# A change to a kernel

A Trainium2 kernel in Tile for eight cores. Each change is traced through the code before it is run; then its result is given, and at the end why.

## The inputs

From the reference program:

~~~python
kernel_name = 'mk_adj_resnorm_d2_adj_r2_7e97f9'
_drawn_inputs = setup_float32
def setup_float32(seed: int=0):
    np.random.seed(seed)
    _w = jnp.asarray
    def _rec_inputs():
        import jax
        import jax.numpy as jnp
        _gk = jax.random.key(0)
        x = -0.000929 + 1 * jax.random.normal(jax.random.fold_in(_gk, 1), (8192, 64), jnp.float32)
        _w = (1.0 + jnp.arange(8192, dtype=jnp.float32)) ** (-0.5)
        _w = _w / _w.mean()
        _pij = jnp.clip(0.000244141 * _w[:, None] * _w[None, :], 0.0, 1.0)
        _a = jax.random.uniform(jax.random.fold_in(_gk, 2), (8192, 8192)) < _pij
        _af = _a.astype(jnp.float32)
        adj = _af
        return (x, adj)
    x, adj = _rec_inputs()
    def _L0_gnn_setup():
        import jax, jax.numpy as jnp
        import numpy as np
        N, D_IN, D_OUT = (8192, 64, 64)
        AVG_DEG = 32.0
        L2_EPS = 1e-12
        key = jax.random.key(0)
        kx, ka, kw, kb = jax.random.split(key, 4)
        X = jax.random.normal(kx, (N, D_IN), dtype=jnp.float32)
        adj = (jax.random.uniform(ka, (N, N)) < AVG_DEG / N).astype(jnp.float32)
        bound = 1.0 / np.sqrt(2 * D_IN)
        W = jax.random.uniform(kw, (2 * D_IN, D_OUT), dtype=jnp.float32, minval=-bound, maxval=bound)
        b = jax.random.uniform(kb, (D_OUT,), dtype=jnp.float32, minval=-bound, maxval=bound)
        return {'X': X, 'adj': adj, 'W': W, 'b': b}
    _L0_gnn_all = _L0_gnn_setup()
    _L0_gnn_in = {k: v for k, v in _L0_gnn_all.items() if k in ('W', 'b')}
    del _L0_gnn_all
    def _L1_gnn_setup():
        import jax, jax.numpy as jnp
        import numpy as np
        HOP = 2
        N = 8192
        HIDDEN = 64
        key = jax.random.key(0)
        k1, k2, k3 = jax.random.split(key, 3)
        user_embs = jax.random.normal(k1, (N, HIDDEN), dtype=jnp.float32)
        adj = jax.random.uniform(k2, (N, N), dtype=jnp.float32)
        limit = float(np.sqrt(6.0 / (2 * HIDDEN + HIDDEN)))
        W = jax.random.uniform(k3, (HOP, 2 * HIDDEN, HIDDEN), dtype=jnp.float32, minval=-limit, maxval=limit)
        return {'user_embs': user_embs, 'adj': adj, 'W': W}
    _L1_gnn_all = _L1_gnn_setup()
    _L1_gnn_in = {k: v for k, v in _L1_gnn_all.items() if k in ('W',)}
    del _L1_gnn_all
    return {'x': x, 'adj': adj, 'L0_gnn_W': _L0_gnn_in['W'], 'L0_gnn_b': _L0_gnn_in['b'], 'L1_gnn_W': _L1_gnn_in['W']}
def setup_float32(seed=0):
    import zlib
    import numpy as np
    out = dict(_drawn_inputs(seed))
    spreads = {}
    factors = {}
    for name, (base, spread) in spreads.items():
        noise = np.random.default_rng([zlib.crc32(name.encode()), seed]).standard_normal(out[name].shape)
        drawn = base * np.exp(spread * noise) if base else spread * noise
        out[name] = jnp.asarray(drawn.astype(out[name].dtype))
    for name, factor in factors.items():
        out[name] = (out[name] * factor).astype(out[name].dtype)
    return out
def setup_inputs():
    return {k: jnp.asarray(v).astype(jnp.bfloat16) for k, v in setup_float32(0).items()}
~~~

## The kernel

This version passes the check below.

~~~python
from concourse import mybir
import concourse.bass as bass
from concourse.masks import make_identity
F32 = mybir.dt.float32
BF = mybir.dt.bfloat16
I32 = mybir.dt.int32
ACT = mybir.ActivationFunctionType
OP = mybir.AluOpType
R = 8
C = 4
CH = 256
KT = 64
D = 64
def input_shard_spec():
    shard = ("core_a", "core_b", "hbm")
    return {"adj": (shard, None), "x": (shard, None)}
def kernel(tc, ins, outs):
    nc = tc.nc
    adj, x, out = ins["adj"], ins["x"], outs[0]
    W0, b0, W1 = ins["L0_gnn_W"], ins["L0_gnn_b"], ins["L1_gnn_W"]
    with (
        tc.sbuf_pool(name="big", bufs=1) as big,
        tc.sbuf_pool(name="stage", bufs=4) as stage,
        tc.sbuf_pool(name="wk", bufs=2) as wk,
        tc.psum_pool(name="ps", bufs=1) as ps,
    ):
        xo = big.tile([128, C, 2, D], BF, name="xo")
        nc.sync.dma_start(out=xo[:], in_=x[:, :].rearrange("(c p s) d -> p c (s d)", c=C, s=2))
        ident = big.tile([128, 128], BF, name="ident")
        make_identity(nc, ident[:])
        nhalf = big.tile([128, 2], F32, name="nhalf")
        nc.vector.memset(nhalf[:], -0.5)
        x0 = big.tile([128, R, C * 2 * D], BF, name="x0")
        x1b_ = big.tile([128, C, R, 2 * D], BF, name="x1r")
        x1r = [x1b_[:, c] for c in range(C)]
        x2b_ = x0[:].rearrange("p r f -> p (r f)").rearrange("p (c r f) -> p c r f", c=C, r=R)
        x2r = [x2b_[:, c] for c in range(C)]
        outr = x1r
        AT = [big.tile([128, KT, CH], BF, name=f"AT{c}") for c in range(C)]
        wst = big.tile([128, 6, D], BF, name="wst")
        bias = big.tile([128, D], BF, name="bias")
        wpad = big.tile([128, 2, 6, D], BF, name="wpad")
        nc.gpsimd.memset(wpad[:], 0.0)
        warm = big.tile([128, 2], F32, name="warm")
        eps = big.tile([128, 1], F32, name="eps")
        nc.vector.memset(eps[:], 1e-5)
        nc.scalar.activation(out=warm[:], in_=eps[:].broadcast_to([128, 2]), func=ACT.Sqrt)
        def weights():
            for h in range(2):
                nc.sync.dma_start(out=wst[64 * h : 64 * h + 64, 0:2, :], in_=W0[:, :].rearrange("(n p) d -> p n d", n=2))
                nc.sync.dma_start(out=wst[64 * h : 64 * h + 64, 2:6, :], in_=W1[:, :, :].rearrange("k (n p) d -> p (k n) d", n=2))
            nc.sync.dma_start(out=bias[:], in_=b0[:].partition_broadcast(128))
            for h in range(2):
                nc.vector.tensor_copy(out=wpad[64 * h : 64 * h + 64, h], in_=wst[64 * h : 64 * h + 64])
        w0t, w0b, w0a = wpad[:, :, 0], wpad[:, :, 1], wst[:, 1]
        w1a, w1x = [wst[:, 2], wst[:, 4]], [wpad[:, :, 3], wpad[:, :, 5]]
        groups = [list(range(8))]
        with tc.collective(
            replica_groups=groups,
            shared_outs=[x0[:], x1b_[:]],
            sems=1 + 3 * C,
        ) as cc:
            sems = list(cc.sems)
            def share(dst, src):
                s = sems.pop(0)
                n = cc.remote_dma_broadcast_einops(dst, src, remote_sem=s, repeat="R p f -> S p R f")
                cc.wait_inc(s, n, acquire=[dst])
            share(x0[:], xo[:].rearrange("p c s d -> p (c s d)"))
            def transposed(srcs, nm):
                t = ps.tile([128, len(srcs), 128], BF, name="tp", tag="epi")
                for k, src in enumerate(srcs):
                    for s in range(2):
                        nc.tensor.transpose(t[64 * s : 64 * s + 64, k, :], src[:, 64 * s : 64 * s + 64], ident[:])
                o = big.tile([128, len(srcs), 128], BF, name=nm)
                nc.vector.tensor_copy(out=o[:], in_=t[:])
                return [o[:, k, :] for k in range(len(srcs))]
            def rows(zp, terms):
                for s in range(2):
                    for k, (lhsT, rhs) in enumerate(terms(s)):
                        for h in range(2):
                            nc.tensor.matmul(
                                zp[64 * h : 64 * h + 64, s, :], lhsT=lhsT[:, 64 * h : 64 * h + 64], rhs=rhs,
                                start=k == 0, stop=k == len(terms(s)) - 1, skip_group_check=True,
                            )
            x1T, x2T, x1b = ([None] * C for _ in range(3))
            x1f = [big.tile([128, 2, D], F32, name=f"x1f{c}") for c in range(C)]
            def prelude():
                zp = ps.tile([128, C, 2, D], F32, name="zp", tag="epi")
                for c in range(C):
                    rows(zp[:, c], lambda s: [(xT[c], w0t[:, s, :])])
                z = big.tile([128, C, 2, D], F32, name="z0")
                nc.vector.tensor_tensor(
                    out=z[:].rearrange("p c s d -> p (c s) d"), in0=zp[:].rearrange("p c s d -> p (c s) d"),
                    in1=bias[:].unsqueeze(1).broadcast_to([128, 2 * C, D]), op=OP.add,
                )
                return [z[:, c] for c in range(C)]
            def rsqrt(dst, src, op, scalar):
                nc.vector.tensor_scalar(out=dst, in0=src, scalar1=scalar, scalar2=None, op0=op)
                nc.gpsimd.tensor_tensor(out=dst, in0=dst, in1=nhalf[:], op=OP.pow)
            def moments(v, fast):
                st = wk.tile([128, 2, 6], F32, name="st")
                mv = wk.tile([128, 2, 2], F32, name="mv")
                for s in range(2):
                    nc.vector.bn_stats(out=st[:, s, :], in_=v[:, s, :])
                for s in range(2):
                    nc.vector.bn_aggr(out=mv[:, s, :], in_=st[:, s, :])
                rs = wk.tile([128, 2], F32, name="rs")
                if fast:
                    nc.scalar.activation(out=rs[:], in_=mv[:, :, 1], func=ACT.Sqrt, bias=eps[:])
                    nc.vector.reciprocal(out=rs[:], in_=rs[:])
                else:
                    rsqrt(rs[:], mv[:, :, 1], OP.add, 1e-5)
                return mv, rs
            def normalise(eng, dst, v, mv, rs):
                for s in range(2):
                    eng.tensor_scalar(
                        out=dst[:, s, :], in0=v[:, s, :], scalar1=mv[:, s, 0:1], scalar2=rs[:, s : s + 1],
                        op0=OP.subtract, op1=OP.mult,
                    )
            dg = [big.tile([128, 2], F32, name=f"dg{c}") for c in range(C)]
            def evict0(agg):
                aT = wk.tile([128, CH], BF, name="aT")
                nc.scalar.copy(out=aT[:], in_=agg[:])
                return aT
            def epi_z(c, aT):
                zp = ps.tile([128, 2, D], F32, name="zq", tag="epi")
                rows(zp, lambda s: [(xT[c], w0b[:, s, :]), (aT[:, 128 * s : 128 * s + 128], w0a)])
                return zp
            def epi_a(c, zp):
                z = wk.tile([128, 2, D], F32, name="z")
                for s in range(2):
                    nc.vector.scalar_tensor_tensor(
                        out=z[:, s, :], in0=zp[:, s, :], scalar=dg[c][:, s : s + 1], in1=z0[c][:, s, :], op0=OP.mult, op1=OP.add
                    )
                rl = wk.tile([128, 2, D], F32, name="rl")
                sq = wk.tile([128, 2, D], F32, name="sq")
                ss = wk.tile([128, 2], F32, name="ss")
                for s in range(2):
                    nc.vector.scalar_tensor_tensor(
                        out=sq[:, s, :], in0=z[:, s, :], scalar=0.0, in1=z[:, s, :], op0=OP.max, op1=OP.mult,
                        accum_out=ss[:, s : s + 1],
                    )
                if c == C - 1:
                    nc.scalar.activation(out=ss[:], in_=ss[:], func=ACT.Sqrt)
                    nc.vector.tensor_scalar(out=ss[:], in0=ss[:], scalar1=1e-12, scalar2=None, op0=OP.max)
                    nc.vector.reciprocal(out=ss[:], in_=ss[:])
                else:
                    rsqrt(ss[:], ss[:], OP.max, 1e-24)
                nc.vector.tensor_scalar(out=rl[:], in0=z[:], scalar1=0.0, scalar2=None, op0=OP.max)
                return rl, ss
            def epi_b(c, rl, ss):
                v = wk.tile([128, 2, D], F32, name="v")
                for s in range(2):
                    nc.vector.scalar_tensor_tensor(
                        out=v[:, s, :], in0=rl[:, s, :], scalar=ss[:, s : s + 1], in1=xo[:, c, s, :], op0=OP.mult, op1=OP.add
                    )
                return v, *moments(v, c == C - 1)
            def epi_c(c, v, mv, rs):
                xb = big.tile([128, 2, D], BF, name=f"x1b{c}")
                normalise(nc.vector, xb, v, mv, rs)
                x1b[c] = xb[:].rearrange("p s d -> p (s d)")
                share(x1r[c], x1b[c])
                normalise(nc.gpsimd, x1f[c], v, mv, rs)
            def load(g):
                c, h = g // 4, g % 4
                a = stage.tile([128, 2, 2048], BF, name="a")
                rows = adj[CH * c : CH * c + CH, :].rearrange("(p b) n -> p b n", b=2)
                for k2 in range(2):
                    nc.sync.dma_start(
                        out=a[:, :, 1024 * k2 : 1024 * k2 + 1024],
                        in_=rows[:, :, 2048 * h + 1024 * k2 : 2048 * h + 1024 * k2 + 1024],
                    )
                return a
            def turn(g, a):
                c, kt0 = g // 4, (g % 4) * 16
                for k2 in range(2):
                    tq = [ps.tile([128, 8, 2, 64], BF, name=f"tq{k2}{h}") for h in range(2)]
                    for k in range(8):
                        col = k2 * 1024 + (k // 2) * 256 + k % 2
                        for b in range(2):
                            for h in range(2):
                                nc.tensor.transpose(
                                    tq[h][:, k, b, :],
                                    a[64 * h : 64 * h + 64, b, col : col + 255 : 2],
                                    ident[64 * h : 64 * h + 64, 64 * h : 64 * h + 64],
                                )
                    k0 = kt0 + k2 * 8
                    at = AT[c][:, k0 : k0 + 8, :].bitcast(I32).rearrange("p k (b h w) -> p k b h w", b=2, h=2)
                    nc.vector.tensor_copy(out=at[:, :, :, 0], in_=tq[0][:].bitcast(I32))
                    nc.scalar.copy(out=at[:, :, :, 1], in_=tq[1][:].bitcast(I32))
            def gather0(g, agg):
                c, kt0 = g // 4, (g % 4) * 16
                for kt in range(kt0, kt0 + 16):
                    r, j = kt // 8, kt % 8
                    hp = (kt % 2) * 64
                    nc.tensor.matmul(
                        agg[hp : hp + 64, :], lhsT=x0[:, r, j * D : (j + 1) * D], rhs=AT[c][:, kt, :],
                        start=kt < 2, stop=kt >= KT - 2, skip_group_check=True,
                    )
            SPLIT = [(1152, 384), (1024, 512), (896, 896), (896, 640)]
            dsum = [big.tile([128, 2, 9], F32, name=f"dsum{c}") for c in range(C)]
            dacc = [big.tile([128, 2, 256], F32, name=f"dacc{k}") for k in range(2)]
            junk = big.tile([128, 1152], BF, name="junk")
            junkv = big.tile([128, 512], BF, name="junkv")
            def pairsum(dst, in0, in1):
                nc.vector.scalar_tensor_tensor(
                    out=junkv[:, 0 : in0.shape[-1]], in0=in0, scalar=1.0, in1=in1, op0=OP.mult, op1=OP.add, accum_out=dst
                )
            def degrees(g, a, between=lambda: None):
                c, h = g // 4, g % 4
                da = dacc[c % 2]
                na, nv = SPLIT[h] if g < 4 * C - 1 else (1024, 1024)
                m, e = na + nv // 2, na + nv
                for b in range(2):
                    nc.scalar.activation(
                        out=junk[:, 0:na], in_=a[:, b, 0:na], func=ACT.Copy, accum_out=dsum[c][:, b, h : h + 1]
                    )
                    pairsum(dsum[c][:, b, 4 + h : 5 + h], a[:, b, na:m], a[:, b, m:e])
                    if b == 0:
                        between()
                parts = [a[:, :, k : k + 256] for k in range(e, 2048, 256)]
                if h > 0:
                    parts = [da[:]] + parts
                for part in parts[1:]:
                    nc.gpsimd.tensor_tensor(out=da[:], in0=parts[0], in1=part, op=OP.add)
                    parts[0] = da[:]
            def degree(c):
                da = dacc[c % 2]
                for b in range(2):
                    pairsum(dsum[c][:, b, 8:9], da[:, b, 0:128], da[:, b, 128:256])
                nc.vector.tensor_reduce(out=dg[c][:], in_=dsum[c][:], axis=mybir.AxisListType.X, op=OP.add)
                nc.vector.tensor_scalar(out=dg[c][:], in0=dg[c][:], scalar1=1.0, scalar2=1.0, op0=OP.add, op1=OP.max)
                nc.vector.reciprocal(out=dg[c][:], in_=dg[c][:])
            class Hop:
                def __init__(self, k, xr, tags):
                    self.acc = [ps.tile([128, 2, CH], F32, name=f"acc{k}{j}", tag=tags[j]) for j in range(2)]
                    self.xr, self.seen = xr, []
                def piece(self, cp, c, part=range(R)):
                    for r in part:
                        first = c % 2 not in [s % 2 for s in self.seen]
                        if r == R - 1:
                            self.seen.append(c)
                        for s in range(2):
                            hp = s * 64
                            nc.tensor.matmul(
                                self.acc[c % 2][hp : hp + 64, c // 2, :],
                                lhsT=self.xr[cp][:, r, s * D : (s + 1) * D],
                                rhs=AT[c][:, r * 8 + cp * 2 + s, :],
                                start=first and r == 0, stop=self.seen.count(c) == C,
                                skip_group_check=True,
                            )
                def evict(self, c):
                    aT = wk.tile([128, CH], BF, name="aT")
                    nc.scalar.copy(out=aT[:], in_=self.acc[c % 2][:, c // 2, :])
                    return aT
            def zed(c, k, aT, xTc):
                zp = ps.tile([128, 2, D], F32, name="zp", tag="epi")
                rows(zp, lambda s: [(xTc, w1x[k][:, s, :]), (aT[:, 128 * s : 128 * s + 128], w1a[k])])
                return zp
            lo, hi = range(4), range(4, 8)
            pieces = {
                8: [(0, 0)], 9: [(0, 1)], 11: [(0, 2, lo)], 12: [(0, 2, hi), (1, 0)], 13: [(1, 1)], 14: [(1, 2)],
            }
            hop1 = Hop(0, x1r, ["acc0", "acc1"])
            G = 4 * C
            engines = {mybir.EngineType.PE, mybir.EngineType.Pool, mybir.EngineType.DVE, mybir.EngineType.Activation}
            with tc.manual_schedule(engines=engines):
                state = None
                for g in range(G):
                    c, h = g // 4, g % 4
                    a = load(g)
                    if g == 1:
                        weights()
                        agg = ps.tile([128, CH], F32, name="agg")
                        gather0(0, agg)
                    turn(g, a)
                    if g > 1:
                        if h == 1:
                            agg = ps.tile([128, CH], F32, name="agg")
                        gather0(g - 1, agg)
                    if c > 0:
                        if h == 0:
                            degree(c - 1)
                        elif h == 1:
                            state = epi_b(c - 1, *state)
                        elif h == 2:
                            epi_c(c - 1, *state)
                    aT = []
                    degrees(g, a, lambda: aT.append(evict0(agg)) if h == 0 and c > 0 else None)
                    for p in pieces.get(g, []):
                        hop1.piece(*p)
                    if h == 0 and c > 0:
                        state = epi_a(c - 1, epi_z(c - 1, aT[0]))
                    if g == 1:
                        xT = transposed([xo[:, c].rearrange("p s d -> p (s d)") for c in range(C)], "xT")
                    if g == 2:
                        z0 = prelude()
                degree(3)
                gather0(G - 1, agg)
                aT = evict0(agg)
                hop1.piece(0, 3, lo)
                zp = epi_z(3, aT)
                st = epi_a(3, zp)
                hop1.piece(0, 3, hi)
                st = epi_b(3, *st)
                hop1.piece(1, 3)
                x1T[0:3] = transposed(x1b[0:3], "x1Ta")
                nc.scalar.activation(out=warm[:], in_=warm[:], func=ACT.Tanh)
                epi_c(3, *st)
                for p in [(2, 0), (2, 1), (2, 2), (2, 3)]:
                    hop1.piece(*p)
                x1T[3:4] = transposed(x1b[3:4], "x1Tb")
                def finish1(c, aT):
                    zp = zed(c, 0, aT, x1T[c])
                    xb = big.tile([128, 2 * D], BF, name=f"x2b{c}")
                    nc.scalar.activation(out=xb[:], in_=zp[:].rearrange("p s d -> p (s d)"), func=ACT.Tanh)
                    share(x2r[c], xb[:])
                    return xb
                def finish2(c, aT):
                    zp = zed(c, 1, aT, x2T[c])
                    x3 = wk.tile([128, 2, D], F32, name="x3")
                    nc.scalar.activation(out=x3[:], in_=zp[:], func=ACT.Tanh)
                    v = wk.tile([128, 2, D], F32, name="v")
                    nc.vector.tensor_tensor(out=v[:], in0=x3[:], in1=x1f[c][:], op=OP.add)
                    ob = big.tile([128, 2, D], BF, name=f"ob{c}")
                    normalise(nc.vector, ob, v, *moments(v, c == C - 1))
                    share(outr[c], ob[:].rearrange("p s d -> p (s d)"))
                    nc.sync.dma_start(
                        out=out[:, :].rearrange("(r c p s) d -> c p r (s d)", r=R, c=C, s=2)[c], in_=outr[c]
                    )
                x2b = []
                for c in range(C):
                    hop1.piece(3, c, range(4))
                    if c > 0:
                        x2b.append(finish1(c - 1, aT))
                    hop1.piece(3, c, range(4, 8))
                    aT = hop1.evict(c)
                hop2 = Hop(1, x2r, ["tq00", "tq10"])
                for c in range(C):
                    hop2.piece(0, c)
                    if c == 0:
                        x2b.append(finish1(C - 1, aT))
                for c in range(C):
                    for cp in range(1, C):
                        hop2.piece(cp, c)
                        if cp == 1 and c > 0:
                            finish2(c - 1, aT)
                        if cp == 1 and c == 0:
                            x2T = transposed([t[:] for t in x2b], "x2T")
                    aT = hop2.evict(c)
                finish2(C - 1, aT)
~~~

## The check

Each version is built for the chip and then run in the instruction-level simulator with its race detector on. The run must end, and the outputs must be finite and agree with the reference within bounds. A version can fail by a data race, a semaphore race, a deadlock, NaN or inf, wrong values, a read of memory that it has not written, or a refusal by the build. The simulator fills memory that was never written with NaN and refuses most reads of bytes that still belong to an earlier tile. Tile gives a tile its slot at its first write; tiles of one tag take their slots in the order in which the code first writes them, while other ready work may be reordered; a deadlock over slots is found when the kernel is built.

## Change 1, to the kernel above

~~~diff
--- before.py
+++ after.py
@@ -25,7 +25,11 @@
         tc.psum_pool(name="ps", bufs=1) as ps,
     ):
         xo = big.tile([128, C, 2, D], BF, name="xo")
-        nc.sync.dma_start(out=xo[:], in_=x[:, :].rearrange("(c p s) d -> p c (s d)", c=C, s=2))
+        for h in range(2):
+            nc.sync.dma_start(
+                out=xo[64 * h : 64 * h + 64].rearrange("p c s d -> p c (s d)"),
+                in_=x[:, :].rearrange("(c p h s) d -> h p c (s d)", c=C, h=2, s=2)[h],
+            )
         ident = big.tile([128, 128], BF, name="ident")
         make_identity(nc, ident[:])
         nhalf = big.tile([128, 2], F32, name="nhalf")
@@ -35,7 +39,11 @@
         x1r = [x1b_[:, c] for c in range(C)]
         x2b_ = x0[:].rearrange("p r f -> p (r f)").rearrange("p (c r f) -> p c r f", c=C, r=R)
         x2r = [x2b_[:, c] for c in range(C)]
-        outr = x1r
+        outr = [
+            x1b_[64 * (c % 2) : 64 * (c % 2) + 64, c // 2 * 2 : c // 2 * 2 + 2]
+            .rearrange("p c r f -> p (c r f)").rearrange("p (r h f) -> p r h f", r=R, h=2)
+            for c in range(C)
+        ]
         AT = [big.tile([128, KT, CH], BF, name=f"AT{c}") for c in range(C)]
         wst = big.tile([128, 6, D], BF, name="wst")
         bias = big.tile([128, D], BF, name="bias")
@@ -61,9 +69,9 @@
             sems=1 + 3 * C,
         ) as cc:
             sems = list(cc.sems)
-            def share(dst, src):
+            def share(dst, src, repeat="R p f -> S p R f", **sizes):
                 s = sems.pop(0)
-                n = cc.remote_dma_broadcast_einops(dst, src, remote_sem=s, repeat="R p f -> S p R f")
+                n = cc.remote_dma_broadcast_einops(dst, src, remote_sem=s, repeat=repeat, sizes=sizes)
                 cc.wait_inc(s, n, acquire=[dst])
             share(x0[:], xo[:].rearrange("p c s d -> p (c s d)"))
             def transposed(srcs, nm):
@@ -164,24 +172,25 @@
             def load(g):
                 c, h = g // 4, g % 4
                 a = stage.tile([128, 2, 2048], BF, name="a")
-                rows = adj[CH * c : CH * c + CH, :].rearrange("(p b) n -> p b n", b=2)
+                src = adj[CH * c : CH * c + CH, :].rearrange("(p h b) n -> h p b n", h=2, b=2)
                 for k2 in range(2):
-                    nc.sync.dma_start(
-                        out=a[:, :, 1024 * k2 : 1024 * k2 + 1024],
-                        in_=rows[:, :, 2048 * h + 1024 * k2 : 2048 * h + 1024 * k2 + 1024],
-                    )
+                    n0 = 2048 * h + 1024 * k2
+                    for r in range(2):
+                        nc.sync.dma_start(
+                            out=a[64 * r : 64 * r + 64, :, 1024 * k2 : 1024 * k2 + 1024], in_=src[r][:, :, n0 : n0 + 1024]
+                        )
                 return a
             def turn(g, a):
                 c, kt0 = g // 4, (g % 4) * 16
                 for k2 in range(2):
                     tq = [ps.tile([128, 8, 2, 64], BF, name=f"tq{k2}{h}") for h in range(2)]
                     for k in range(8):
-                        col = k2 * 1024 + (k // 2) * 256 + k % 2
+                        col = k2 * 1024 + (k // 2) * 256
                         for b in range(2):
                             for h in range(2):
                                 nc.tensor.transpose(
                                     tq[h][:, k, b, :],
-                                    a[64 * h : 64 * h + 64, b, col : col + 255 : 2],
+                                    a[64 * h : 64 * h + 64, b, col : col + 256].rearrange("r (p q s) -> r s q p", q=2, s=2)[:, k % 2],
                                     ident[64 * h : 64 * h + 64, 64 * h : 64 * h + 64],
                                 )
                     k0 = kt0 + k2 * 8
@@ -324,9 +333,10 @@
                     nc.vector.tensor_tensor(out=v[:], in0=x3[:], in1=x1f[c][:], op=OP.add)
                     ob = big.tile([128, 2, D], BF, name=f"ob{c}")
                     normalise(nc.vector, ob, v, *moments(v, c == C - 1))
-                    share(outr[c], ob[:].rearrange("p s d -> p (s d)"))
+                    share(outr[c], ob[:].rearrange("p s d -> p (s d)"), "R (h p) f -> S p R h f", h=2)
                     nc.sync.dma_start(
-                        out=out[:, :].rearrange("(r c p s) d -> c p r (s d)", r=R, c=C, s=2)[c], in_=outr[c]
+                        out=out[:, :].rearrange("(r c p q) d -> c p r (q d)", r=R, c=C, q=4)[c],
+                        in_=outr[c].rearrange("p r h f -> p r (h f)"),
                     )
                 x2b = []
                 for c in range(C):
~~~

### Trace

1. Hunks in order.
 - `xo` load: one DMA becomes two, one per 64-partition half, with row order `(c p h s)`.
 - `outr`: no longer `x1r`. Each entry is a 64-partition view of a pair of `x1b_` chunks, shaped [64, 8, 2, 128].
 - `share`: gains `repeat` and `sizes`; the semaphore list is unchanged.
 - `load`: four DMAs per `a` tile instead of two, with row order `(p h b)`.
 - `turn`: the transpose's input becomes a [64, 2, 64] view of 256 columns. The `tq` banks and `AT` writes are unchanged.
 - `finish2`: the share takes the new pattern, and the output DMA has runs of four rows.

2. The `xo` rows. `x` on a core is 1024 rows; `(c p h s)` with c=4, h=2, s=2 gives p=64. Index `[h]` leaves [64, 4, 128], and `xo[64 * h : 64 * h + 64]` rearranged is [64, 4, 128]. So `xo[64h+p, c, s]` holds local row 256c + 4p + 2h + s. First: partition 0, c=0, s=0 is row 0. Partition 64, s=1 is row 3. Last: partition 127, c=3, s=1 is 768+252+2+1 = 1023. The (s d) merge is contiguous because h lies outside s. All 128 partitions are written by the two DMAs, before `share(x0[:], ...)` and `transposed(...)` read `xo`; Tile tracks both writers.

3. Do the rows of `adj` carry the same labels? `src = adj[...].rearrange("(p h b) n -> h p b n", h=2, b=2)` has p=64. `src[r]` goes to partitions 64r..64r+63, so `a[64r+p, b]` is row 256c + 4p + 2r + b. This is the `xo` label with s=b. `n0` = 2048h + 1024·k2: for g=0 it is 0 and 1024; for g=6 (h=2) 4096 and 5120; for g=15 (h=3) 6144 and 7168, ending at 8192. Destination and source are both [64, 2, 1024], and four writes fill the whole tile. Columns 0:1024 and 1024:2048 on both halves are covered, so `degrees` reads no unwritten byte.

4. Do the columns in `turn` match the partition labels of `x0`? The view is `a[64h.., b, col:col+256]`, `(p q s) -> s q p`, then `[:, k % 2]`. Flattened free index 64q+p selects column col + 4p + 2q + s with s = k%2. Output partition P = 64q+p, so `AT[c][P, kt]` holds the column for node offset 4p+2q+s, exactly what `xo` put at partition P.
 Trips:
 - k2=0, k=0: col=0, s=0; P=0 is column 0, P=64 is column 2, P=127 is 254.
 - k2=0, k=3: col=256, s=1; P=65 is 256+4+2+1 = 263. There `xo[65, 1, 1]` is 256+4+2+1 = 263.
 - k2=1, k=7: col=1024+768=1792, s=1; P=127 is 2047, the last column of the tile, in bounds.
 Dropping `k % 2` from `col` is right because s is now chosen by the index.

5. Is the operand legal? The partition dim is still dim 0, one row per step, as the SBUF page of the Trainium skill requires. The later dims are element steps of 2 (count 2) and 4 (count 64), both within the partition's row. Free size is 128, contraction 64, and the identity slice [64, 64] stands on the same partitions as the data, so the output is [128, 64] as before. Elements are bf16 at 2-byte-aligned starts. The output runs of 64 elements are unit-step, even and 4-byte aligned, which is the condition the PSUM page states for a 2-byte transpose to land correctly. Row halves h=0 and h=1 still write separate tiles `tq[0]` and `tq[1]`, each 8·2·64·2 = 2048 bytes, one bank. Whether the builder's transpose insists on a two-dimensional input is not in the printed lines; nothing shown refuses it.

6. Row side of `AT`: free index b·128 + h·64 + w comes from `a[64h+w, b]`, i.e. b·128 + P. `rows` uses `aT[:, 128 * s : 128 * s + 128]`, giving output partition P for s. `dg[c][P, b]`, `z0`, `xo[:, c, s, :]` and `x1f` use the same P, s. The permutation is therefore carried consistently through hop 0, and through `Hop.piece`, which pairs `xr[cp][:, r, s*D...]` with `AT[c][:, r*8+cp*2+s, :]`. No line there depends on the old 2p+s order.

7. `outr` shapes. `x1b_[64*(c%2):..., c//2*2 : +2]` is [64, 2, 8, 128], contiguous as 2048 elements, re-split to (r=8, h=2, f=128). Regions: c=0 partitions 0–63 chunks 0,1; c=1 partitions 64–127 chunks 0,1; c=2 partitions 0–63 chunks 2,3; c=3 partitions 64–127 chunks 2,3. They are disjoint and all inside `shared_outs`.

8. Can a remote write to `outr[0]` hit `x1r[1]`, which `outr[0]` did not cover before, while another core still reads it? The readers are hop 1 matmuls only. A core sends its last x2 chunk in `finish1(C - 1, aT)`, after `hop1.evict(3)`, which waits for `hop1.piece(3, 3, ...)`, the last hop 1 matmul; the TensorE page says matmuls complete in program order. `finish2(0, aT)` uses `hop2.evict(0)`, which needs `piece(3, 0)`, reading `x2r[3]` from all eight cores. Hence every core has finished all its hop 1 reads, and received every x1 chunk, before any `ob` is shared. Widening the region from one chunk to two does not matter, since the chain covers all four chunks.
 Does the out DMA of `outr[0]` clash with the arrival of `outr[1]`? Partitions 0–63 against 64–127: separate bytes.

9. The share pattern. Source [128, 128] as `(h p) f` with h=2 gives p=64; the destination `p R h f` matches [64, 8, 2, 128]. `sems` has 13 entries; pops are 1 + 4 + 4 + 4 = 13, each with its own count `n` and `wait_inc`. Could the source become one access pattern with h stepping 64 partitions in a later dim, which the DMA page warns mis-addresses? That depends on how `remote_dma_broadcast_einops` splits a grouped partition axis, and its body, with its `sizes` argument, is left out. The printed lines do not show such a pattern being formed; `n` comes from the same call, so a split into more DMAs would be counted.

10. Output DMA. `(r c p q) d -> c p r (q d)` with r=8, c=4, q=4 gives p=64; `[c]` is [64, 8, 256]. The source `p r (h f)` is [64, 8, 256]. Element h·128 + s·64 + d pairs with q·64 + d, q = 2h+s, so row 1024r + 256c + 4p + 2h + s, the label of step 2. Middle case: r=2, c=1, p=5, h=1, s=0 writes row 2048+256+20+2 = 2326; `ob[69, 0]` on core 2 is local row 278, and 2048+278 = 2326. All four c cover every row.

11. Weighing. Labels agree at all five places where the order appears (x, adj rows, adj columns, shared chunks, output). No new space is taken, and PSUM tags and semaphore counts are unaltered. The riskiest new access is the remote write into the doubled `x1b_` region, closed by `hop2.piece(cp, c)` with cp=3 coming before `finish2(0, aT)`. What remains open is acceptance of the grouped-partition broadcast and the three-dimensional transpose input by the builder, which would show as a refusal. The forecast is that the version passes.

Verdict before the run: it passes the check (chance of passing: 80 in 100).

### Result

The version was refused by the build.

~~~text
AssertionError: matmul: the stationary operand (lhsT) lowers to [[4096, 64], [2, 2], [4, 64]], which must be a [K, M] pattern with exactly one free dimension (got 3 dims including the partition dim); slice or rearrange lhsT so its free dims merge (the compiler back end: "RHS AP can only have one free dimension")
~~~

## Trying a fix

The builder takes the input of `nc.tensor.transpose` as the stationary operand and allows it one free dimension. In `turn`, a row of `a` holds 2 * 2048 = 4096 elements, so `[4096, 64]` is the partition dim. The new `rearrange("r (p q s) -> r s q p", q=2, s=2)[:, k % 2]` leaves q as `[2, 2]` and p as `[4, 64]`. They cannot merge: q, step 2, is outside p, step 4. The old slice `col : col + 255 : 2` had one dim. Step 5 named this shape and let it stand. A repair in `turn` alone has to keep the order 64q + p on the output partitions with one step per operand. One transpose per q does that, with 64 columns of step 4 written at partition 64q. Going back to step 2 would break the labels of `xo`. The other printed `lhsT` operands each have one free dim.

~~~diff
--- before.py
+++ after.py
@@ -189,9 +189,11 @@
                         for b in range(2):
                             for h in range(2):
-                                nc.tensor.transpose(
-                                    tq[h][:, k, b, :],
-                                    a[64 * h : 64 * h + 64, b, col : col + 256].rearrange("r (p q s) -> r s q p", q=2, s=2)[:, k % 2],
-                                    ident[64 * h : 64 * h + 64, 64 * h : 64 * h + 64],
-                                )
+                                for q in range(2):
+                                    c0 = col + 2 * q + k % 2
+                                    nc.tensor.transpose(
+                                        tq[h][64 * q : 64 * q + 64, k, b, :],
+                                        a[64 * h : 64 * h + 64, b, c0 : c0 + 253 : 4],
+                                        ident[64 * h : 64 * h + 64, 64 * h : 64 * h + 64],
+                                    )
                     k0 = kt0 + k2 * 8
                     at = AT[c][:, k0 : k0 + 8, :].bitcast(I32).rearrange("p k (b h w) -> p k b h w", b=2, h=2)
~~~

Each stationary operand is now `[[4096, 64], [4, 64]]`. The largest `c0` is 1795, whose slice ends at 2048, inside the tile. Partition 64q + p still receives column col + 4p + 2q + s, and both halves of each `tq` tile are written. Each bank keeps one row half h, so no two row tiles meet there. No tile or semaphore is added. The remaining risk is the grouped-partition broadcast in `finish2`, which the build may not have reached. Chance of passing: 77 in 100.

The patched version passed the check.

The run confirms that the patched version passes in the build and the simulator; it was not run on a chip. The patch cures the fault for the check and keeps the row order of four. It gives up one thing: each transpose of 128 columns becomes two of 64. The grouped broadcast in `finish2`, named as the remaining risk, passed with it, though no run tested that hunk alone.

## Why change 1 failed

The rule that decides comes from the message: the stationary operand has a partition dim and one free dimension. It reaches the transpose because, as the TensorE page of the Trainium skill states, a transpose is a matmul, `out = in.T @ identity`, and a matmul computes `lhsT.T @ rhs`. Before the change the strided slice had a single step, and the partition labels followed that same order, so no second dim was needed.

On a chip. The build refuses this version, so no program exists and nothing reaches a chip.

The trace in hindsight. Step 5 went wrong. It asked whether the operand is legal and wrote its pattern correctly, "element steps of 2 (count 2) and 4 (count 64)", then closed most of the question with the partition rule, element alignment and the output's 2-byte transpose rule. All of those hold, but none is a rule on the shape of the stationary operand. The rest was left at "nothing shown refuses it", which closes on the absence of a rule.

The printed code was a warning. Its other stationary operands, such as `src[:, 64 * s : 64 * s + 64]` and `x0[:, r, j * D : (j + 1) * D]`, are plain slices, and the change was the first to leave two dims. A merge test shows it: the outer step, 2, is not 4 × 64 = 256.

Step 11 listed the transpose input among what remained open, "which would show as a refusal", yet ranked the remote write into `x1b_` as riskier. The labels of steps 2 to 4 hold, and the patched version rests on them: it produces the same order 64q + p with two one-step slices, and it passed.

To carry over. When a change rearranges a stationary operand, be it the `lhsT` of a matmul or the input of a TensorE transpose, write its lowered [step, count] pairs and check that all dims after the partition merge into one (outer step = inner step × inner count).
